# A change to a kernel

A Trainium2 kernel in raw Bass. Each change is traced through the code before it is run; then its result is given, and at the end why.

## The inputs

From the reference program:

~~~python
kernel_name = 'mk_recurrent_d1_jaxref_r8_3ba1ff'
~~~

The reference program's inputs, by name, type and shape:

~~~text
L0_attn_hidden_states: float32 [16, 256, 128]
L0_attn_w_dec_attn: float32 [128, 128]
L0_attn_w_out: float32 [128, 256]
L0_attn_b_out: float32 [128]
L0_ffn_wqkv: float32 [2, 128, 1536]
L0_ffn_q_scale: float32 [2, 64]
L0_ffn_k_scale: float32 [2, 64]
L0_ffn_wo: float32 [2, 512, 128]
L0_ffn_ln_g: float32 [2, 128]
L0_ffn_ln_b: float32 [2, 128]
L0_ffn_w1: float32 [2, 128, 682]
L0_ffn_b1: float32 [2, 682]
L0_ffn_w2: float32 [2, 341, 128]
L0_ffn_b2: float32 [2, 128]
~~~

## The kernel

This version passes the check below. Parts that the changes do not touch are left out, as marked.

~~~python
import numpy as np
import concourse.bass as bass
from concourse import mybir
from contextlib import ExitStack
F32 = mybir.dt.float32
BF16 = mybir.dt.bfloat16
ALU = mybir.AluOpType
ACT = mybir.ActivationFunctionType
AXX = mybir.AxisListType.X
P = 128
BATCH = 16
SEQ = 256
TPS = SEQ // P
NT = BATCH * TPS
D = 128
HALF = D // 2
LAYERS = 2
HEADS = 8
DH = 64
INNER = HEADS * DH
WIN = 64
NCH = INNER // P
HID = int(D * 4 * 2 / 3)
HC = 114
NHC = 3
HSIZE = [HC, HC, HID - 2 * HC]
EPS = 1e-5
MASKED = -(2.0 ** 126)
QK_SCALE = 8.0
def program(nc, x, w_dec, w_outT, b_out, wqkv, qk_scale, wo, ln_gb, w1, b1, w2, b2,
            rope, masks, identity, out):
    with ExitStack() as ctx:
        def sb(name, shape, dt=F32):
            return ctx.enter_context(nc.sbuf_tensor(name, shape, dt))
        def sem(name):
            return ctx.enter_context(nc.semaphore(name))
        x_in = sb("x_in", [P, NT, D])
        x_res = sb("x_res", [P, NT, D])
        s_all = sb("s_all", [P, NT, D])
        h_shift = sb("h_shift", [P, NT, HALF])
        ident = sb("ident", [P, P])
# ... lines 42 to 76 left out
        x_stage = sb("x_stage", [P, TPS, D])
        hT = sb("hT", [P, SEQ + 1])
        sq = sb("sq", [P, 2 * HEADS, DH])
        ssq = sb("ssq", [P, 2 * HEADS])
        ssq_c = sb("ssq_c", [P, 2 * HEADS])
        rnorm = sb("rnorm", [P, TPS, 2 * HEADS])
        qa = sb("qa", [P, INNER])
        qb = sb("qb", [P, INNER])
        qrot = sb("qrot", [P, INNER])
# ... lines 86 to 88 left out
        krot = sb("krot", [P, INNER])
        qT = sb("qT", [P, NCH, P])
        kT = sb("kT", [P, NCH, SEQ])
        v_sb = sb("v_sb", [P, TPS, INNER])
        v_mid = sb("v_mid", [P, INNER])
        smax = sb("smax", [P, 2, 4])
        nbias = sb("nbias", [P, 2, 4])
        prob = sb("prob", [P, 2, 4 * P])
        den = sb("den", [P, 2, 4])
        rden = sb("rden", [P, 2, 4])
        pT = sb("pT", [P, 2, 4 * P])
        o_sb = sb("o_sb", [P, INNER])
        oT = sb("oT", [P, NCH, P])
# ... lines 102 to 107 left out
        psum = ctx.enter_context(nc.psum_tensor("psum", [P, 8, 512], F32))
        B = [psum[:, i, :] for i in range(8)]
# ... lines 110 to 140 left out
        xT_ready = sem("xT_ready")
        hT_ready = sem("hT_ready")
        q_ready = sem("q_ready")
        k_ready = sem("k_ready")
        v_ready = sem("v_ready")
        sq_ready = sem("sq_ready")
# ... lines 147 to 149 left out
        qab_ready = sem("qab_ready")
        khat_ready = sem("khat_ready")
        kab_ready = sem("kab_ready")
        qrot_ready = sem("qrot_ready")
        krot_ready = sem("krot_ready")
        qT_ready = sem("qT_ready")
        qT_copied = sem("qT_copied")
        kT_ready = sem("kT_ready")
        kT_copied = sem("kT_copied")
        v_copied = sem("v_copied")
        vmid_ready = sem("vmid_ready")
        s_ready = sem("s_ready")
        smax_ready = sem("smax_ready")
        nbias_ready = sem("nbias_ready")
        p_ready = sem("p_ready")
        pTe_ready = sem("pTe_ready")
        pTe_copied = sem("pTe_copied")
        pTo_ready = sem("pTo_ready")
        pTo_copied = sem("pTo_copied")
        o_ready = sem("o_ready")
        rden_ready = sem("rden_ready")
        o_scaled = sem("o_scaled")
        oT_ready = sem("oT_ready")
        oT_copied = sem("oT_copied")
        y_ready = sem("y_ready")
        x_done = sem("x_done")
# ... lines 176 to 187 left out
        N_CONST = 15
        def tile(buf, n):
            return buf[:, bass.ds(n, 1), :].rearrange("p a d -> p (a d)")
        def pair(buf, s):
            return buf[:, bass.ds(TPS * s, TPS), :]
        def heads(ap):
            return ap.rearrange("p (h e) -> p h e", e=DH)
        def later(count):
            return not (isinstance(count, int) and count == 0)
        def swapped(ap):
            return ap.rearrange("p (h k e) -> p h k e", k=2, e=DH // 2)[:, :, ::-1, :]
        def table(i, t):
            return rope_l[:, i, t, :].unsqueeze(1).broadcast_to([P, HEADS, DH])
        def table2(i, t):
            return rope_l[:, i, t, :].rearrange("p (k e) -> p k e", k=2).unsqueeze(1).broadcast_to(
                [P, HEADS, 2, DH // 2])
        block = ctx.enter_context(nc.Block())
        @block.sync
        def _(sp):
            sp.dma_start(x_in[:], x.rearrange("(n p) d -> p n d", p=P)).then_inc(x_loaded, 16)
            loads = [
                (ident[:], identity), (mask_f32[:], masks), (rope_sb[:], rope), (w_dec_sb[:], w_dec),
                (w_out_sb[:], w_outT), (b_out_sb[:], b_out.partition_broadcast(P)),
                (qk_scale_sb[:], qk_scale.partition_broadcast(P)),
                (wqkv_sb[:, 0, :], wqkv[0]), (wqkv_sb[:, 1, :], wqkv[1]), (wo_sb[:, 0], wo[0]), (wo_sb[:, 1], wo[1]),
                (ln_sb[:], ln_gb), (b1_sb[:], b1), (w2_sb[:], w2), (b2_sb[:], b2.partition_broadcast(P)),
            ]
            assert len(loads) == N_CONST
            for dst, src in loads:
                sp.dma_start(dst, src).then_inc(const_loaded, 16)
            with sp.Fori(0, LAYERS) as l:
                sp.wait_ge(seq_done, l * BATCH + BATCH)
                sp.dma_start(w1_sb[:], w1[bass.ds(l, 1)].rearrange("a p f -> (a p) f")).then_inc(w1_loaded, 16)
                with sp.Fori(0, BATCH) as s:
                    m = l * BATCH + s
                    sp.wait_ge(shifted, m * 32 + 32)
                    sp.wait_ge(x_done, m * TPS + TPS)
                    sp.dma_start(h_shift[1:P, bass.ds(TPS * s, TPS), :],
                                 x_res[0:P - 1, bass.ds(TPS * s, TPS), HALF:D]).then_inc(shifted, 16)
                    sp.dma_start(h_shift[0:1, bass.ds(TPS * s + 1, 1), :],
                                 x_res[P - 1:P, bass.ds(TPS * s, 1), HALF:D]).then_inc(shifted, 16)
            for c in range(NT // 4):
                sp.wait_ge(fin_ready, c + 1)
                sp.dma_start(out.rearrange("(n p) d -> p n d", p=P)[:, 4 * c:4 * c + 4, :],
                             fin[:, c % 2, :].rearrange("p (n d) -> p n d", n=4)).then_inc(stored[c % 2], 16)
            for i in range(2):
                sp.wait_ge(stored[i], 16 * (NT // 8))
        @block.gpsimd
        def _(pool):
            pool.wait_ge(const_made, 3)
            def inverse_std(i):
                pool.wait_ge(var_made, i + 1)
                pool.tensor_tensor(rstd[:], var_eps[:], minus_half[:, 0:TPS], ALU.pow).then_inc(rstd_made, 1)
            with pool.Fori(0, BATCH) as s:
                inverse_std(s)
                pool.wait_ge(xn_ready, s + 1)
                pool.tensor_copy(pair(x_res, s), xn[:]).then_inc(xn_saved, 1)
            def inverse_norms(t, n):
                pool.wait_ge(ssq_ready, n + 1)
                pool.tensor_tensor(rnorm[:, t, :], ssq_c[:], minus_half[:], ALU.pow).then_inc(rnorm_ready, 1)
            def q_sum(n, first=False):
                pool.wait_ge(qab_ready, n + 1)
                if not first:
                    pool.wait_ge(qT_ready, n)
                pool.tensor_tensor(qrot[:], qa[:], qb[:], ALU.add).then_inc(qrot_ready, 1)
            def k_sum(n, first=False):
                pool.wait_ge(kab_ready, n + 1)
                if not first:
                    pool.wait_ge(kT_ready, n)
                pool.tensor_tensor(krot[:], ka[:], kb[:], ALU.add).then_inc(krot_ready, 1)
            with pool.Fori(0, LAYERS) as l:
                n0 = l * NT
                pool.wait_ge(seq_done, l * BATCH + BATCH)
                inverse_norms(0, n0)
                q_sum(n0, first=True)
                k_sum(n0, first=True)
                inverse_norms(1, n0 + 1)
                q_sum(n0 + 1)
                def attend(s, t, last):
                    n = n0 + TPS * s + t
                    if not (last and t):
                        k_sum(n + 1)
                    if not last:
                        inverse_norms(t, n + 2)
                        q_sum(n + 2)
                with pool.Fori(0, BATCH - 1) as s:
                    for t in range(TPS):
                        attend(s, t, False)
                for t in range(TPS):
                    attend(BATCH - 1, t, True)
                with pool.Fori(0, BATCH) as s:
                    m = l * BATCH + s
                    inverse_std(m + BATCH)
                    pool.wait_ge(hn_ready, m + 1)
                    pool.tensor_tensor(pair(x_res, s), pair(x_res, s),
                                       b2_sb[:, bass.ds(l, 1), :].broadcast_to([P, TPS, D]),
                                       ALU.add).then_inc(b2_added, 1)
            for c in range(NT // 4):
                g = gate[:, c % 2, :]
                pool.wait_ge(tanh_done, BATCH)
                pool.wait_ge(silu_ready, c + 1)
                pool.tensor_tensor(g, g, s_all[:, 4 * c:4 * c + 4, :].rearrange("p n d -> p (n d)"),
                                   ALU.mult).then_inc(gated, 1)
        @block.scalar
        def _(act):
            act.wait_ge(const_loaded, 16 * N_CONST)
            act.activation(mask_sb[:], mask_f32[:], ACT.Copy)
            act.activation(ident_bf[:], ident[:], ACT.Copy).then_inc(const_made, 1)
            def dec_transposed(s):
                act.wait_ge(xnT_ready, s + 1)
                act.activation(xnT[:], B[0][:, 0:SEQ], ACT.Copy).then_inc(xnT_copied, 1)
                act.wait_ge(dq_ready, s + 1)
                act.activation(dq[:], B[1][:, 0:SEQ], ACT.Copy).then_inc(dq_copied, 1)
# ... lines 301 to 307 left out
            def dec_rest(s):
                act.wait_ge(dctxT_ready, s + 1)
                act.activation(dctxT[:], B[5][:, 0:SEQ], ACT.Copy).then_inc(dctxT_copied, 1)
                act.wait_ge(seq_done, s + 1)
                act.activation(pair(s_all, s), pair(s_all, s), ACT.Tanh).then_inc(tanh_done, 1)
# ... lines 313 to 318 left out
            dec_rest(BATCH - 1)
            def stage(s, t, n):
                act.wait_ge(xT_ready, n - TPS + 1)
                act.activation(x_stage[:, t, :], tile(x_res, TPS * s + t), ACT.Copy).then_inc(x_staged, 1)
            def token_shift(t, n):
                act.wait_ge(xT_ready, n + 1)
                act.activation(hT[0:HALF, t * P:(t + 1) * P], B[5][0:HALF, 0:P], ACT.Copy)
                act.activation(hT[HALF:P, t * P + 1:(t + 1) * P + 1], B[5][HALF:P, 0:P],
                               ACT.Copy).then_inc(hT_ready, 1)
            def squares(n, first=False):
                if not first:
                    act.wait_ge(ssq_summed, n)
                act.wait_ge(q_ready, n + 1)
                act.activation(sq[:, 0:HEADS, :], heads(B[0]), ACT.Square).then_inc(sq_ready, 1)
                act.wait_ge(k_ready, n + 1)
                act.activation(sq[:, HEADS:2 * HEADS, :], heads(B[1]), ACT.Square).then_inc(sq_ready, 1)
            def values(t, n, vmid_count=None):
                act.wait_ge(v_ready, n + 1)
                if vmid_count is not None:
                    act.wait_ge(vmid_ready, vmid_count)
                act.activation(v_sb[:, t, :], B[2], ACT.Copy).then_inc(v_copied, 1)
            def q_transposed(n):
                act.wait_ge(qT_ready, n + 1)
                act.activation(qT[:].rearrange("p c n -> p (c n)"), B[6], ACT.Copy).then_inc(qT_copied, 1)
            def k_transposed(t, n):
                act.wait_ge(kT_ready, n + 1)
                act.activation(kT[:, :, t * P:(t + 1) * P], B[6].rearrange("p (c n) -> p c n", c=NCH),
                               ACT.Copy).then_inc(kT_copied, 1)
            def exps(t, n):
                for e in range(2):
                    act.wait_ge(nbias_ready, 2 * n + e + 1)
                    for j in range(4):
                        h = 2 * j + e
                        ins = act.activation(prob[:, e, j * P:(j + 1) * P], B[3 + e][:, j * P:(j + 1) * P], ACT.Exp,
                                             bias=nbias[:, e, j:j + 1], scale=rnorm[:, t, h:h + 1],
                                             accum_out=den[:, e, j:j + 1])
                    ins.then_inc(p_ready, 1)
            with act.Fori(0, LAYERS) as l:
                n0 = l * NT
                act.wait_ge(xn_saved, BATCH)
                act.wait_ge(seq_done, l * BATCH + BATCH)
                act.activation(x_stage[:], x_res[:, 0:TPS, :], ACT.Copy).then_inc(x_staged, TPS)
                token_shift(0, n0)
                squares(n0, first=True)
                values(0, n0)
                token_shift(1, n0 + 1)
                q_transposed(n0)
                k_transposed(0, n0)
                squares(n0 + 1)
                values(1, n0 + 1)
                def attend(s, t, last):
                    n = n0 + TPS * s + t
                    if not last:
                        stage(s + 1, t, n + 2)
                        token_shift(t, n + 2)
                    exps(t, n)
                    act.wait_ge(pTo_ready, n + 1)
                    act.activation(pT[:, 1, :], B[5], ACT.Copy).then_inc(pTo_copied, 1)
                    if not last:
                        squares(n + 2)
                    if not (last and t):
                        q_transposed(n + 1)
                    if not last:
                        values(t, n + 2, l * BATCH + s + 1 if t == 0 else None)
                    act.wait_ge(oT_ready, n + 1)
                    act.activation(oT[:].rearrange("p c n -> p (c n)"), B[5], ACT.Copy).then_inc(oT_copied, 1)
                    if not (last and t):
                        k_transposed(1 - t, n + 1)
                with act.Fori(0, BATCH - 1) as s:
                    for t in range(TPS):
                        attend(s, t, False)
                for t in range(TPS):
                    attend(BATCH - 1, t, True)
                def gelus(m):
                    for j in range(NHC):
                        act.wait_ge(up_ready, m * NHC + j + 1)
                        H = HSIZE[j]
                        act.activation(gl[0:H, j, :], B[j][0:H, SEQ:2 * SEQ], ACT.Gelu,
                                       bias=b1_l[0:H, NHC + j:NHC + j + 1]).then_inc(gelu_ready, 1)
                gelus(l * BATCH)
                with act.Fori(1, BATCH) as s:
# ... lines 400 to 407 left out
        def _(dve):
# ... lines 409 to 413 left out
            def norm_scale(dst, src, t, inc=None):
                ins = dve.tensor_scalar(dst, src, mean_var[:, t, 0:1], rstd[:, t:t + 1], ALU.subtract, ALU.mult)
                if inc is not None:
                    ins.then_inc(inc, 1)
# ... lines 418 to 433 left out
            def dec_saves(s):
                dve.wait_ge(u_ready, s + 1)
                dve.tensor_tensor(pair(s_all, s), B[6][:, 0:SEQ].rearrange("p (t d) -> p t d", t=TPS),
                                  b_out_sb[:].unsqueeze(1).broadcast_to([P, TPS, D]), ALU.add).then_inc(u_saved, 1)
# ... lines 438 to 456 left out
            def dec_out(s):
                dve.wait_ge(u_saved, s + 1)
                dve.wait_ge(dout_ready, s + 1)
                dve.tensor_tensor(pair(s_all, s), B[7][:, 0:SEQ].rearrange("p (t d) -> p t d", t=TPS), pair(s_all, s),
                                  ALU.add).then_inc(seq_done, 1)
            dec_stats(0)
            dec_norm(0)
# ... lines 464 to 468 left out
            def dec_turn(s, ahead):
                dec_rest(s, ahead)
                if ahead:
                    dec_max(s + 1)
                dec_out(s)
                if ahead > 1:
                    dec_norm(s + 2)
                if ahead > 2:
                    dec_stats(s + 3)
            with dve.Fori(0, BATCH - 3) as s:
                dec_turn(s, 3)
            for s in range(BATCH - 3, BATCH):
                dec_turn(s, BATCH - 1 - s)
            def sums(n, first=False):
                dve.wait_ge(sq_ready, 2 * n + 2)
                if not first:
                    dve.wait_ge(rnorm_ready, n)
                dve.tensor_reduce(ssq[:], sq[:], AXX, ALU.add).then_inc(ssq_summed, 1)
                dve.wait_ge(ssq_summed, n + 1)
                dve.tensor_scalar(ssq_c[:], ssq[:], 1e-24, None, ALU.max).then_inc(ssq_ready, 1)
            def rope_q(t, n, first=False):
                if not first:
                    dve.wait_ge(qrot_ready, n)
                dve.wait_ge(q_ready, n + 1)
                dve.tensor_tensor(heads(qa[:]), heads(B[0]), table(0, t), ALU.mult)
                dve.tensor_tensor(qb[:].rearrange("p (h k e) -> p h k e", k=2, e=DH // 2), swapped(B[0]),
                                  table2(1, t), ALU.mult).then_inc(qab_ready, 1)
            def rope_k(t, n, first=False):
                dve.wait_ge(rnorm_ready, n + 1)
                dve.wait_ge(k_ready, n + 1)
                dve.tensor_tensor(heads(khat[:]), heads(B[1]),
                                  rnorm[:, t, HEADS:2 * HEADS].unsqueeze(2).broadcast_to([P, HEADS, DH]),
                                  ALU.mult).then_inc(khat_ready, 1)
                dve.wait_ge(khat_ready, n + 1)
                if not first:
                    dve.wait_ge(krot_ready, n)
                dve.tensor_tensor(heads(ka[:]), heads(khat[:]), table(2, t), ALU.mult)
                dve.tensor_tensor(kb[:].rearrange("p (h k e) -> p h k e", k=2, e=DH // 2), swapped(khat[:]),
                                  table2(3, t), ALU.mult).then_inc(kab_ready, 1)
            def middle_values(n):
                dve.wait_ge(v_copied, n + 1)
                dve.tensor_copy(v_mid[0:WIN, :], v_sb[0:WIN, 1, :])
                dve.tensor_copy(v_mid[WIN:P, :], v_sb[WIN:P, 0, :]).then_inc(vmid_ready, 1)
            def maxima(t, n):
                for e in range(2):
                    dve.wait_ge(s_ready, 2 * n + e + 1)
                    dve.tensor_reduce(smax[:, e, :], B[3 + e].rearrange("p (j k) -> p j k", j=4), AXX,
                                      ALU.max).then_inc(smax_ready, 1)
                    dve.wait_ge(smax_ready, 2 * n + e + 1)
                    dve.scalar_tensor_tensor(out=nbias[:, e, :], in0=smax[:, e, :], scalar=-1.0,
                                             in1=rnorm[:, t, e:HEADS:2], op0=ALU.mult,
                                             op1=ALU.mult).then_inc(nbias_ready, 1)
            with dve.Fori(0, LAYERS) as l:
                n0 = l * NT
                dve.wait_ge(seq_done, l * BATCH + BATCH)
# ... lines 524 to 526 left out
                dve.tensor_copy(ln_l[:], tile(ln_sb, l))
                dve.tensor_copy(b1_l[:], tile(b1_sb, l)).then_inc(tables_ready, 1)
                dve.wait_ge(tables_ready, l + 1)
                sums(n0, first=True)
                rope_q(0, n0, first=True)
                rope_k(0, n0, first=True)
                sums(n0 + 1)
                rope_q(1, n0 + 1)
                def attend(s, t, last):
                    n = n0 + TPS * s + t
                    maxima(t, n)
                    if not (last and t):
                        rope_k(1 - t, n + 1)
                    if t == 0:
                        middle_values(n + 1)
                    dve.wait_ge(pTe_ready, n + 1)
                    dve.tensor_copy(pT[:, 0, :], B[6]).then_inc(pTe_copied, 1)
                    dve.wait_ge(p_ready, 2 * n + 2)
                    dve.reciprocal(rden[:], den[:]).then_inc(rden_ready, 1)
                    dve.wait_ge(rden_ready, n + 1)
                    dve.wait_ge(o_ready, n + 1)
                    dve.tensor_tensor(o_sb[:].rearrange("p (j e d) -> p j e d", e=2, d=DH),
                                      B[7].rearrange("p (j e d) -> p j e d", e=2, d=DH),
                                      rden[:].rearrange("p e j -> p j e").unsqueeze(3).broadcast_to([P, 4, 2, DH]),
                                      ALU.mult).then_inc(o_scaled, 1)
                    if not last:
                        sums(n + 2)
                        rope_q(t, n + 2)
                    dve.wait_ge(y_ready, n + 1)
                    xt = tile(x_res, TPS * s + t)
                    dve.tensor_tensor(xt, B[7][:, 0:D], xt, ALU.add).then_inc(x_done, 1)
                with dve.Fori(0, BATCH - 1) as s:
                    for t in range(TPS):
                        attend(s, t, False)
                for t in range(TPS):
                    attend(BATCH - 1, t, True)
                def norm(s, m):
                    dve.wait_ge(shifted, 32 * m + 64)
                    dve.wait_ge(x_done, TPS * m + TPS)
                    for t in range(TPS):
                        dve.bn_stats(stats[:, t, 0:6], x_res[:, bass.ds(TPS * s + t, 1), 0:HALF].rearrange("p a d -> p (a d)"))
                        ins = dve.bn_stats(stats[:, t, 6:12], tile(h_shift, TPS * s + t))
                    dve.drain()
                    for t in range(TPS):
                        ins = dve.bn_aggr(mean_var[:, t, :], stats[:, t, :])
                    ins.then_inc(aggregated, 1)
                    dve.wait_ge(aggregated, BATCH + m + 1)
                    dve.tensor_scalar(var_eps[:], mean_var[:, :, 1], EPS, None, ALU.add).then_inc(var_made, 1)
                def norm_apply(s, m, first=False):
                    dve.wait_ge(rstd_made, BATCH + m + 1)
                    if not first:
# ... lines 578 to 586 left out
                def hidden(m):
                    for j in range(NHC):
                        H = HSIZE[j]
# ... lines 590 to 602 left out
                def turn(s, ahead):
                    m = l * BATCH + s
                    if ahead > 0:
                        norm_apply(s + 1, m + 1)
                    hidden(m)
                    if ahead > 0:
                        normed(m + 1)
                    if ahead > 1:
                        norm(s + 2, m + 2)
                    added(s, m)
# ... lines 613 to 624 left out
        def _(pe):
# ... lines 626 to 678 left out
            dec_scores(0)
            def dec_turn(s, last):
                if not last:
                    dec_transpose(s + 1)
                dec_p_transpose(s)
                if not last:
                    dec_project(s + 1)
                dec_context(s)
                if not last:
                    dec_scores(s + 1)
                dec_c_transpose(s)
                dec_output(s)
            with pe.Fori(0, BATCH - 1) as s:
                dec_turn(s, False)
            dec_turn(BATCH - 1, True)
            def x_transpose(t, n):
                pe.wait_ge(x_staged, n + 1)
                pe.transpose(B[5][:, 0:P], x_stage[:, t, :], ident[:]).then_inc(xT_ready, 1)
            def project(l, t, i, bank_free, ready, n, first=False):
                if not first:
                    pe.wait_ge(bank_free, n)
                pe.matmul(B[i], hT[:, t * P:(t + 1) * P],
                          wqkv_sb[:, bass.ds(l, 1), i * INNER:(i + 1) * INNER].rearrange("p a f -> p (a f)"),
                          start=True, stop=True).then_inc(ready, 1)
            def project_qk(l, t, n, first=False):
                pe.wait_ge(hT_ready, n + 1)
                project(l, t, 0, qab_ready, q_ready, n, first)
                project(l, t, 1, khat_ready, k_ready, n, first)
            def project_v(l, t, n, first=False):
                project(l, t, 2, v_copied, v_ready, n, first)
            def transpose4(bank, src, inc):
                for c in range(4):
                    ins = pe.transpose(bank[:, c * P:(c + 1) * P], src[:, c * P:(c + 1) * P], ident[:])
                ins.then_inc(inc, 1)
            def q_transpose(n):
                pe.wait_ge(qrot_ready, n + 1)
                transpose4(B[6], qrot, qT_ready)
            def k_transpose(n):
                pe.wait_ge(krot_ready, n + 1)
                pe.wait_ge(qT_copied, n + 1)
                transpose4(B[6], krot, kT_ready)
            def scores(t, n, e):
                pe.wait_ge(kT_copied, n + 1)
                r = slice(e * DH, (e + 1) * DH)
                S = B[3 + e]
                pe.matmul(S, ident_bf[:], win_mask[t], start=True, stop=False, skip_group_check=True)
                for j in range(4):
                    o = slice(j * P, (j + 1) * P)
                    if t == 0:
                        ins = pe.matmul(S[:, o], qT[r, j, :], kT[r, j, 0:P], start=False, stop=j == 3,
                                        skip_group_check=True)
                    else:
                        pe.matmul(S[0:WIN, o].rearrange("p (w k) -> p w k", w=2), qT[r, j, 0:WIN],
                                  kT[r, j, :].rearrange("p (w k) -> p w k", k=WIN)[:, 2:0:-1, :], start=False,
                                  stop=j == 3, skip_group_check=True)
                        ins = pe.matmul(S[WIN:P, o], qT[r, j, WIN:P], kT[r, j, P:2 * P], start=False, stop=j == 3,
                                        skip_group_check=True)
                ins.then_inc(s_ready, 1)
            def apply_values(t, n, s_count):
                pe.wait_ge(p_ready, 2 * n + 1)
                transpose4(B[6], prob[:, 0, :], pTe_ready)
                pe.wait_ge(p_ready, 2 * n + 2)
                transpose4(B[5], prob[:, 1, :], pTo_ready)
                pe.wait_ge(v_copied, n + 1)
                if t:
                    pe.wait_ge(vmid_ready, s_count)
                for e in range(2):
                    pe.wait_ge((pTe_copied, pTo_copied)[e], n + 1)
                    for j in range(4):
                        h = slice((2 * j + e) * DH, (2 * j + e + 1) * DH)
                        pe.matmul(B[7][0:WIN, h], pT[:, e, j * P:j * P + WIN], (v_mid if t else v_sb[:, 0, :])[:, h],
                                  start=True, stop=True)
                        ins = pe.matmul(B[7][WIN:P, h], pT[:, e, j * P + WIN:(j + 1) * P], v_sb[:, t, h],
                                        start=True, stop=True)
                ins.then_inc(o_ready, 1)
            def output(l, n):
                pe.wait_ge(oT_copied, n + 1)
                for c in range(NCH):
                    ins = pe.matmul(B[7][:, 0:D], oT[:, c, :],
                                    wo_sb[:, bass.ds(l, 1), c, :].rearrange("p a d -> p (a d)"), start=c == 0,
                                    stop=c == NCH - 1)
                ins.then_inc(y_ready, 1)
            with pe.Fori(0, LAYERS) as l:
                n0 = l * NT
                pe.wait_ge(seq_done, l * BATCH + BATCH)
                x_transpose(0, n0)
                project_qk(l, 0, n0, first=True)
                project_v(l, 0, n0, first=True)
                x_transpose(1, n0 + 1)
                q_transpose(n0)
                k_transpose(n0)
                project_qk(l, 1, n0 + 1)
                project_v(l, 1, n0 + 1)
                def attend(s, t, last):
                    n = n0 + TPS * s + t
                    scores(t, n, 0)
                    if not last:
                        x_transpose(t, n + 2)
                    scores(t, n, 1)
                    if not last:
                        project_qk(l, t, n + 2)
                    apply_values(t, n, l * BATCH + s + 1)
                    if not (last and t):
                        q_transpose(n + 1)
                    if not last:
                        project_v(l, t, n + 2)
                    pe.wait_ge(o_scaled, n + 1)
                    transpose4(B[5], o_sb, oT_ready)
                    if not (last and t):
                        k_transpose(n + 1)
                    output(l, n)
                with pe.Fori(0, BATCH - 1) as s:
                    for t in range(TPS):
                        attend(s, t, False)
                for t in range(TPS):
                    attend(BATCH - 1, t, True)
                def hn_transpose(m):
                    pe.wait_ge(hn_ready, m + 1)
                    for t in range(TPS):
                        ins = pe.transpose(B[6][:, t * P:(t + 1) * P], hn[:, t, :], ident[:])
                    ins.then_inc(hnT_ready, 1)
                def up(m):
                    pe.wait_ge(hnT_copied, m + 1)
                    for j in range(NHC):
                        H = HSIZE[j]
# ... lines 804 to 807 left out
                def down(m):
                    pe.wait_ge(seq_done, BATCH + m)
                    for j in range(NHC):
                        H = HSIZE[j]
# ... lines 812 to 829 left out
    first = np.block([[causal, none], [band, causal]])
# ... lines 831 to 843 left out
    scale = base[None, :] ** power[:, None]
    scale = np.concatenate([scale, scale], axis=-1)
# ... lines 846 to 851 left out
def kernel(**inputs):
# ... lines 853 to 880 left out
    aps = [nc.dram_tensor(k, v.shape, mybir.dt.from_np(v.dtype), kind="ExternalInput").ap() for k, v in arrays.items()]
    out = nc.dram_tensor("out", (BATCH * SEQ, D), F32, kind="ExternalOutput").ap()
# ... lines 883 to 886 left out
~~~

## The check

Each version is built for the chip and then run in the instruction-level simulator with its race detector on. The run must end, and the outputs must be finite and agree with the reference within bounds. A version can fail by a data race, a semaphore race, a deadlock, NaN or inf, wrong values, a read of memory that it has not written, or a refusal by the build. The simulator fills memory that was never written with NaN and refuses most reads of bytes that still belong to an earlier tile.

## Change 1, to the kernel above

~~~diff
--- before.py
+++ after.py
@@ -201,6 +201,17 @@
         def table2(i, t):
             return rope_l[:, i, t, :].rearrange("p (k e) -> p k e", k=2).unsqueeze(1).broadcast_to(
                 [P, HEADS, 2, DH // 2])
+        def pipeline(engine, turn):
+            turn(-2, 1, {3})
+            turn(-1, 0, {2, 3, 4})
+            turn(-1, 1, {1, 2, 3, 4})
+            with engine.Fori(0, BATCH - TPS) as s:
+                for t in range(TPS):
+                    turn(s, t, {0, 1, 2, 3, 4})
+            turn(BATCH - 2, 0, {0, 1, 2, 3})
+            turn(BATCH - 2, 1, {0, 1, 2})
+            turn(BATCH - 1, 0, {0, 1})
+            turn(BATCH - 1, 1, {0})
         block = ctx.enter_context(nc.Block())
         @block.sync
         def _(sp):
@@ -242,15 +253,17 @@
                 inverse_std(s)
                 pool.wait_ge(xn_ready, s + 1)
                 pool.tensor_copy(pair(x_res, s), xn[:]).then_inc(xn_saved, 1)
-            def inverse_norms(t, n):
+            def inverse_norms(t, n, first):
                 pool.wait_ge(ssq_ready, n + 1)
+                if not first:
+                    pool.wait_ge(p_ready, 2 * n - 2)
                 pool.tensor_tensor(rnorm[:, t, :], ssq_c[:], minus_half[:], ALU.pow).then_inc(rnorm_ready, 1)
-            def q_sum(n, first=False):
+            def q_sum(n, first):
                 pool.wait_ge(qab_ready, n + 1)
                 if not first:
                     pool.wait_ge(qT_ready, n)
                 pool.tensor_tensor(qrot[:], qa[:], qb[:], ALU.add).then_inc(qrot_ready, 1)
-            def k_sum(n, first=False):
+            def k_sum(n, first):
                 pool.wait_ge(kab_ready, n + 1)
                 if not first:
                     pool.wait_ge(kT_ready, n)
@@ -258,23 +271,14 @@
             with pool.Fori(0, LAYERS) as l:
                 n0 = l * NT
                 pool.wait_ge(seq_done, l * BATCH + BATCH)
-                inverse_norms(0, n0)
-                q_sum(n0, first=True)
-                k_sum(n0, first=True)
-                inverse_norms(1, n0 + 1)
-                q_sum(n0 + 1)
-                def attend(s, t, last):
+                def turn(s, t, steps):
                     n = n0 + TPS * s + t
-                    if not (last and t):
-                        k_sum(n + 1)
-                    if not last:
-                        inverse_norms(t, n + 2)
-                        q_sum(n + 2)
-                with pool.Fori(0, BATCH - 1) as s:
-                    for t in range(TPS):
-                        attend(s, t, False)
-                for t in range(TPS):
-                    attend(BATCH - 1, t, True)
+                    if 2 in steps:
+                        inverse_norms(t, n + 2, first=0 not in steps)
+                        k_sum(n + 2, first=1 not in steps)
+                    if 3 in steps:
+                        q_sum(n + 3, first=2 not in steps)
+                pipeline(pool, turn)
                 with pool.Fori(0, BATCH) as s:
                     m = l * BATCH + s
                     inverse_std(m + BATCH)
@@ -322,73 +326,67 @@
                 act.activation(x_stage[:, t, :], tile(x_res, TPS * s + t), ACT.Copy).then_inc(x_staged, 1)
             def token_shift(t, n):
                 act.wait_ge(xT_ready, n + 1)
-                act.activation(hT[0:HALF, t * P:(t + 1) * P], B[5][0:HALF, 0:P], ACT.Copy)
-                act.activation(hT[HALF:P, t * P + 1:(t + 1) * P + 1], B[5][HALF:P, 0:P],
+                act.activation(hT[0:HALF, t * P:(t + 1) * P], B[0][0:HALF, 0:P], ACT.Copy)
+                act.activation(hT[HALF:P, t * P + 1:(t + 1) * P + 1], B[0][HALF:P, 0:P],
                                ACT.Copy).then_inc(hT_ready, 1)
-            def squares(n, first=False):
+            def squares(n, i, first):
                 if not first:
                     act.wait_ge(ssq_summed, n)
-                act.wait_ge(q_ready, n + 1)
-                act.activation(sq[:, 0:HEADS, :], heads(B[0]), ACT.Square).then_inc(sq_ready, 1)
-                act.wait_ge(k_ready, n + 1)
-                act.activation(sq[:, HEADS:2 * HEADS, :], heads(B[1]), ACT.Square).then_inc(sq_ready, 1)
-            def values(t, n, vmid_count=None):
+                act.wait_ge((q_ready, k_ready)[i], n + 1)
+                act.activation(sq[:, i * HEADS:(i + 1) * HEADS, :], heads(B[i]), ACT.Square).then_inc(sq_ready, 1)
+            def values(t, n, first, vmid_count):
                 act.wait_ge(v_ready, n + 1)
-                if vmid_count is not None:
-                    act.wait_ge(vmid_ready, vmid_count)
+                if not first:
+                    act.wait_ge(o_ready, n - 1)
+                    if t == 0:
+                        act.wait_ge(vmid_ready, vmid_count)
                 act.activation(v_sb[:, t, :], B[2], ACT.Copy).then_inc(v_copied, 1)
             def q_transposed(n):
                 act.wait_ge(qT_ready, n + 1)
                 act.activation(qT[:].rearrange("p c n -> p (c n)"), B[6], ACT.Copy).then_inc(qT_copied, 1)
             def k_transposed(t, n):
                 act.wait_ge(kT_ready, n + 1)
-                act.activation(kT[:, :, t * P:(t + 1) * P], B[6].rearrange("p (c n) -> p c n", c=NCH),
+                act.activation(kT[:, :, t * P:(t + 1) * P], B[5].rearrange("p (c n) -> p c n", c=NCH),
                                ACT.Copy).then_inc(kT_copied, 1)
-            def exps(t, n):
-                for e in range(2):
-                    act.wait_ge(nbias_ready, 2 * n + e + 1)
-                    for j in range(4):
-                        h = 2 * j + e
-                        ins = act.activation(prob[:, e, j * P:(j + 1) * P], B[3 + e][:, j * P:(j + 1) * P], ACT.Exp,
-                                             bias=nbias[:, e, j:j + 1], scale=rnorm[:, t, h:h + 1],
-                                             accum_out=den[:, e, j:j + 1])
-                    ins.then_inc(p_ready, 1)
+            def exps(t, n, e):
+                act.wait_ge(nbias_ready, 2 * n + e + 1)
+                for j in range(4):
+                    h = 2 * j + e
+                    ins = act.activation(prob[:, e, j * P:(j + 1) * P], B[3 + e][:, j * P:(j + 1) * P], ACT.Exp,
+                                         bias=nbias[:, e, j:j + 1], scale=rnorm[:, t, h:h + 1],
+                                         accum_out=den[:, e, j:j + 1])
+                ins.then_inc(p_ready, 1)
             with act.Fori(0, LAYERS) as l:
                 n0 = l * NT
                 act.wait_ge(xn_saved, BATCH)
                 act.wait_ge(seq_done, l * BATCH + BATCH)
                 act.activation(x_stage[:], x_res[:, 0:TPS, :], ACT.Copy).then_inc(x_staged, TPS)
-                token_shift(0, n0)
-                squares(n0, first=True)
-                values(0, n0)
-                token_shift(1, n0 + 1)
-                q_transposed(n0)
-                k_transposed(0, n0)
-                squares(n0 + 1)
-                values(1, n0 + 1)
-                def attend(s, t, last):
+                def turn(s, t, steps):
                     n = n0 + TPS * s + t
-                    if not last:
-                        stage(s + 1, t, n + 2)
-                        token_shift(t, n + 2)
-                    exps(t, n)
-                    act.wait_ge(pTo_ready, n + 1)
-                    act.activation(pT[:, 1, :], B[5], ACT.Copy).then_inc(pTo_copied, 1)
-                    if not last:
-                        squares(n + 2)
-                    if not (last and t):
-                        q_transposed(n + 1)
-                    if not last:
-                        values(t, n + 2, l * BATCH + s + 1 if t == 0 else None)
-                    act.wait_ge(oT_ready, n + 1)
-                    act.activation(oT[:].rearrange("p c n -> p (c n)"), B[5], ACT.Copy).then_inc(oT_copied, 1)
-                    if not (last and t):
-                        k_transposed(1 - t, n + 1)
-                with act.Fori(0, BATCH - 1) as s:
-                    for t in range(TPS):
-                        attend(s, t, False)
-                for t in range(TPS):
-                    attend(BATCH - 1, t, True)
+                    u = 1 - t
+                    if 0 in steps:
+                        act.wait_ge(pTo_ready, n + 1)
+                        act.activation(pT[:, 1, :], B[5], ACT.Copy).then_inc(pTo_copied, 1)
+                    if 3 in steps:
+                        token_shift(u, n + 3)
+                    if 1 in steps:
+                        exps(u, n + 1, 0)
+                        exps(u, n + 1, 1)
+                    if 3 in steps:
+                        squares(n + 3, 0, first=2 not in steps)
+                    if 0 in steps:
+                        act.wait_ge(oT_ready, n + 1)
+                        act.activation(oT[:].rearrange("p c n -> p (c n)"), B[5], ACT.Copy).then_inc(oT_copied, 1)
+                    if 2 in steps:
+                        values(t, n + 2, first=0 not in steps, vmid_count=l * BATCH + s + 1)
+                    if 3 in steps:
+                        squares(n + 3, 1, first=2 not in steps)
+                    if 4 in steps:
+                        stage(s + 2, t, n + 4)
+                    if 2 in steps:
+                        q_transposed(n + 2)
+                        k_transposed(t, n + 2)
+                pipeline(act, turn)
                 def gelus(m):
                     for j in range(NHC):
                         act.wait_ge(up_ready, m * NHC + j + 1)
@@ -479,26 +477,27 @@
                 dec_turn(s, 3)
             for s in range(BATCH - 3, BATCH):
                 dec_turn(s, BATCH - 1 - s)
-            def sums(n, first=False):
+            def sums(n, first):
                 dve.wait_ge(sq_ready, 2 * n + 2)
                 if not first:
                     dve.wait_ge(rnorm_ready, n)
                 dve.tensor_reduce(ssq[:], sq[:], AXX, ALU.add).then_inc(ssq_summed, 1)
                 dve.wait_ge(ssq_summed, n + 1)
                 dve.tensor_scalar(ssq_c[:], ssq[:], 1e-24, None, ALU.max).then_inc(ssq_ready, 1)
-            def rope_q(t, n, first=False):
+            def rope_q(t, n, first):
+                dve.wait_ge(q_ready, n + 1)
                 if not first:
                     dve.wait_ge(qrot_ready, n)
-                dve.wait_ge(q_ready, n + 1)
                 dve.tensor_tensor(heads(qa[:]), heads(B[0]), table(0, t), ALU.mult)
                 dve.tensor_tensor(qb[:].rearrange("p (h k e) -> p h k e", k=2, e=DH // 2), swapped(B[0]),
                                   table2(1, t), ALU.mult).then_inc(qab_ready, 1)
-            def rope_k(t, n, first=False):
+            def normed_k(t, n):
                 dve.wait_ge(rnorm_ready, n + 1)
                 dve.wait_ge(k_ready, n + 1)
                 dve.tensor_tensor(heads(khat[:]), heads(B[1]),
                                   rnorm[:, t, HEADS:2 * HEADS].unsqueeze(2).broadcast_to([P, HEADS, DH]),
                                   ALU.mult).then_inc(khat_ready, 1)
+            def rope_k(t, n, first):
                 dve.wait_ge(khat_ready, n + 1)
                 if not first:
                     dve.wait_ge(krot_ready, n)
@@ -509,15 +508,14 @@
                 dve.wait_ge(v_copied, n + 1)
                 dve.tensor_copy(v_mid[0:WIN, :], v_sb[0:WIN, 1, :])
                 dve.tensor_copy(v_mid[WIN:P, :], v_sb[WIN:P, 0, :]).then_inc(vmid_ready, 1)
-            def maxima(t, n):
-                for e in range(2):
-                    dve.wait_ge(s_ready, 2 * n + e + 1)
-                    dve.tensor_reduce(smax[:, e, :], B[3 + e].rearrange("p (j k) -> p j k", j=4), AXX,
-                                      ALU.max).then_inc(smax_ready, 1)
-                    dve.wait_ge(smax_ready, 2 * n + e + 1)
-                    dve.scalar_tensor_tensor(out=nbias[:, e, :], in0=smax[:, e, :], scalar=-1.0,
-                                             in1=rnorm[:, t, e:HEADS:2], op0=ALU.mult,
-                                             op1=ALU.mult).then_inc(nbias_ready, 1)
+            def maxima(t, n, e):
+                dve.wait_ge(s_ready, 2 * n + e + 1)
+                dve.tensor_reduce(smax[:, e, :], B[3 + e].rearrange("p (j k) -> p j k", j=4), AXX,
+                                  ALU.max).then_inc(smax_ready, 1)
+                dve.wait_ge(smax_ready, 2 * n + e + 1)
+                dve.scalar_tensor_tensor(out=nbias[:, e, :], in0=smax[:, e, :], scalar=-1.0,
+                                         in1=rnorm[:, t, e:HEADS:2], op0=ALU.mult,
+                                         op1=ALU.mult).then_inc(nbias_ready, 1)
             with dve.Fori(0, LAYERS) as l:
                 n0 = l * NT
                 dve.wait_ge(seq_done, l * BATCH + BATCH)
@@ -527,39 +525,40 @@
                 dve.tensor_copy(ln_l[:], tile(ln_sb, l))
                 dve.tensor_copy(b1_l[:], tile(b1_sb, l)).then_inc(tables_ready, 1)
                 dve.wait_ge(tables_ready, l + 1)
-                sums(n0, first=True)
-                rope_q(0, n0, first=True)
-                rope_k(0, n0, first=True)
-                sums(n0 + 1)
-                rope_q(1, n0 + 1)
-                def attend(s, t, last):
+                def turn(s, t, steps):
                     n = n0 + TPS * s + t
-                    maxima(t, n)
-                    if not (last and t):
-                        rope_k(1 - t, n + 1)
-                    if t == 0:
-                        middle_values(n + 1)
-                    dve.wait_ge(pTe_ready, n + 1)
-                    dve.tensor_copy(pT[:, 0, :], B[6]).then_inc(pTe_copied, 1)
-                    dve.wait_ge(p_ready, 2 * n + 2)
-                    dve.reciprocal(rden[:], den[:]).then_inc(rden_ready, 1)
-                    dve.wait_ge(rden_ready, n + 1)
-                    dve.wait_ge(o_ready, n + 1)
-                    dve.tensor_tensor(o_sb[:].rearrange("p (j e d) -> p j e d", e=2, d=DH),
-                                      B[7].rearrange("p (j e d) -> p j e d", e=2, d=DH),
-                                      rden[:].rearrange("p e j -> p j e").unsqueeze(3).broadcast_to([P, 4, 2, DH]),
-                                      ALU.mult).then_inc(o_scaled, 1)
-                    if not last:
-                        sums(n + 2)
-                        rope_q(t, n + 2)
-                    dve.wait_ge(y_ready, n + 1)
-                    xt = tile(x_res, TPS * s + t)
-                    dve.tensor_tensor(xt, B[7][:, 0:D], xt, ALU.add).then_inc(x_done, 1)
-                with dve.Fori(0, BATCH - 1) as s:
-                    for t in range(TPS):
-                        attend(s, t, False)
-                for t in range(TPS):
-                    attend(BATCH - 1, t, True)
+                    u = 1 - t
+                    if 0 in steps:
+                        dve.wait_ge(p_ready, 2 * n + 2)
+                        dve.reciprocal(rden[:], den[:]).then_inc(rden_ready, 1)
+                        dve.wait_ge(pTe_ready, n + 1)
+                        dve.tensor_copy(pT[:, 0, :], B[6]).then_inc(pTe_copied, 1)
+                    if 1 in steps:
+                        maxima(u, n + 1, 0)
+                    if 2 in steps:
+                        normed_k(t, n + 2)
+                    if 1 in steps:
+                        maxima(u, n + 1, 1)
+                    if 0 in steps:
+                        dve.wait_ge(rden_ready, n + 1)
+                        dve.wait_ge(o_ready, n + 1)
+                        dve.tensor_tensor(o_sb[:].rearrange("p (j e d) -> p j e d", e=2, d=DH),
+                                          B[7].rearrange("p (j e d) -> p j e d", e=2, d=DH),
+                                          rden[:].rearrange("p e j -> p j e").unsqueeze(3).broadcast_to([P, 4, 2, DH]),
+                                          ALU.mult).then_inc(o_scaled, 1)
+                    if 2 in steps:
+                        rope_k(t, n + 2, first=1 not in steps)
+                    if 3 in steps:
+                        rope_q(u, n + 3, first=2 not in steps)
+                    if 0 in steps:
+                        dve.wait_ge(y_ready, n + 1)
+                        xt = tile(x_res, TPS * s + t)
+                        dve.tensor_tensor(xt, B[7][:, 0:D], xt, ALU.add).then_inc(x_done, 1)
+                    if 3 in steps:
+                        sums(n + 3, first=2 not in steps)
+                    if 2 in steps and t == 1:
+                        middle_values(n + 2)
+                pipeline(dve, turn)
                 def norm(s, m):
                     dve.wait_ge(shifted, 32 * m + 64)
                     dve.wait_ge(x_done, TPS * m + TPS)
@@ -691,33 +690,22 @@
             with pe.Fori(0, BATCH - 1) as s:
                 dec_turn(s, False)
             dec_turn(BATCH - 1, True)
-            def x_transpose(t, n):
+            def x_transpose(t, n, first):
                 pe.wait_ge(x_staged, n + 1)
-                pe.transpose(B[5][:, 0:P], x_stage[:, t, :], ident[:]).then_inc(xT_ready, 1)
-            def project(l, t, i, bank_free, ready, n, first=False):
                 if not first:
-                    pe.wait_ge(bank_free, n)
+                    pe.wait_ge(qab_ready, n)
+                    pe.wait_ge(sq_ready, 2 * n - 1)
+                pe.transpose(B[0][:, 0:P], x_stage[:, t, :], ident[:]).then_inc(xT_ready, 1)
+            def project(l, t, i, ready):
                 pe.matmul(B[i], hT[:, t * P:(t + 1) * P],
                           wqkv_sb[:, bass.ds(l, 1), i * INNER:(i + 1) * INNER].rearrange("p a f -> p (a f)"),
                           start=True, stop=True).then_inc(ready, 1)
-            def project_qk(l, t, n, first=False):
-                pe.wait_ge(hT_ready, n + 1)
-                project(l, t, 0, qab_ready, q_ready, n, first)
-                project(l, t, 1, khat_ready, k_ready, n, first)
-            def project_v(l, t, n, first=False):
-                project(l, t, 2, v_copied, v_ready, n, first)
             def transpose4(bank, src, inc):
                 for c in range(4):
                     ins = pe.transpose(bank[:, c * P:(c + 1) * P], src[:, c * P:(c + 1) * P], ident[:])
                 ins.then_inc(inc, 1)
-            def q_transpose(n):
-                pe.wait_ge(qrot_ready, n + 1)
-                transpose4(B[6], qrot, qT_ready)
-            def k_transpose(n):
-                pe.wait_ge(krot_ready, n + 1)
+            def scores(t, n, e):
                 pe.wait_ge(qT_copied, n + 1)
-                transpose4(B[6], krot, kT_ready)
-            def scores(t, n, e):
                 pe.wait_ge(kT_copied, n + 1)
                 r = slice(e * DH, (e + 1) * DH)
                 S = B[3 + e]
@@ -735,10 +723,6 @@
                                         skip_group_check=True)
                 ins.then_inc(s_ready, 1)
             def apply_values(t, n, s_count):
-                pe.wait_ge(p_ready, 2 * n + 1)
-                transpose4(B[6], prob[:, 0, :], pTe_ready)
-                pe.wait_ge(p_ready, 2 * n + 2)
-                transpose4(B[5], prob[:, 1, :], pTo_ready)
                 pe.wait_ge(v_copied, n + 1)
                 if t:
                     pe.wait_ge(vmid_ready, s_count)
@@ -761,37 +745,48 @@
             with pe.Fori(0, LAYERS) as l:
                 n0 = l * NT
                 pe.wait_ge(seq_done, l * BATCH + BATCH)
-                x_transpose(0, n0)
-                project_qk(l, 0, n0, first=True)
-                project_v(l, 0, n0, first=True)
-                x_transpose(1, n0 + 1)
-                q_transpose(n0)
-                k_transpose(n0)
-                project_qk(l, 1, n0 + 1)
-                project_v(l, 1, n0 + 1)
-                def attend(s, t, last):
+                def turn(s, t, steps):
                     n = n0 + TPS * s + t
-                    scores(t, n, 0)
-                    if not last:
-                        x_transpose(t, n + 2)
-                    scores(t, n, 1)
-                    if not last:
-                        project_qk(l, t, n + 2)
-                    apply_values(t, n, l * BATCH + s + 1)
-                    if not (last and t):
-                        q_transpose(n + 1)
-                    if not last:
-                        project_v(l, t, n + 2)
-                    pe.wait_ge(o_scaled, n + 1)
-                    transpose4(B[5], o_sb, oT_ready)
-                    if not (last and t):
-                        k_transpose(n + 1)
-                    output(l, n)
-                with pe.Fori(0, BATCH - 1) as s:
-                    for t in range(TPS):
-                        attend(s, t, False)
-                for t in range(TPS):
-                    attend(BATCH - 1, t, True)
+                    u = 1 - t
+                    if 2 in steps:
+                        if 1 in steps:
+                            pe.wait_ge(v_copied, n + 2)
+                        project(l, t, 2, v_ready)
+                    if 0 in steps:
+                        if 1 in steps:
+                            pe.wait_ge(qT_copied, n + 2)
+                        pe.wait_ge(p_ready, 2 * n + 1)
+                        transpose4(B[6], prob[:, 0, :], pTe_ready)
+                        if 1 in steps:
+                            pe.wait_ge(kT_copied, n + 2)
+                        pe.wait_ge(p_ready, 2 * n + 2)
+                        transpose4(B[5], prob[:, 1, :], pTo_ready)
+                    if 1 in steps:
+                        scores(u, n + 1, 0)
+                    if 3 in steps:
+                        x_transpose(u, n + 3, first=2 not in steps)
+                    if 1 in steps:
+                        scores(u, n + 1, 1)
+                    if 0 in steps:
+                        apply_values(t, n, l * BATCH + s + 1)
+                    if 3 in steps:
+                        pe.wait_ge(hT_ready, n + 4)
+                        project(l, u, 0, q_ready)
+                    if 0 in steps:
+                        pe.wait_ge(o_scaled, n + 1)
+                        transpose4(B[5], o_sb, oT_ready)
+                    if 3 in steps:
+                        if 2 in steps:
+                            pe.wait_ge(khat_ready, n + 3)
+                        project(l, u, 1, k_ready)
+                    if 0 in steps:
+                        output(l, n)
+                    if 2 in steps:
+                        pe.wait_ge(qrot_ready, n + 3)
+                        transpose4(B[6], qrot, qT_ready)
+                        pe.wait_ge(krot_ready, n + 3)
+                        transpose4(B[5], krot, kT_ready)
+                pipeline(pe, turn)
                 def hn_transpose(m):
                     pe.wait_ge(hn_ready, m + 1)
                     for t in range(TPS):
~~~

### Trace

1. The hunks, in order.
- Helper `pipeline`: calls `turn(s, t, steps)` from (-2,1) to (15,1), with a `Fori` over 14 values of s.
- Pool: `inverse_norms` gains a `p_ready` wait; `k_sum`/`q_sum` are reordered.
- ACT: `token_shift` reads B[0] instead of B[5]; `squares` is split by half; `values` waits on `o_ready`; `k_transposed` reads B[5]; `exps` is split by e.
- DVE: `normed_k` is split from `rope_k`; `maxima` is split; `rope_q` now runs before `sums`; `middle_values` moves to turns with t == 1.
- PE: `x_transpose` writes B[0] with two new waits; K transposes go to B[5]; bank waits become inline.

2. Trip counts. (-2,1) gives n = n0-3, so step 3 handles tile n0 with u = 0. (-1,0) gives step 2 tile n0, step 3 tile n0+1 and step 4 tile n0+2 through `stage(1, 0, n0+2)`. (-1,1) gives step 1 tile n0. The loop ends at n = n0+27, staging n0+31. (14,0) does step 3 for n0+31, (14,1) step 2 for n0+31, (15,0) step 1 for n0+31, and (15,1) step 0 for n0+31. Steps 0 to 3 each get 32 tiles. Negative n appears only inside wait sums such as n+3+1; all are positive where used. The `x_res` index in `stage` uses s+2 >= 1.

3. Does B[0] survive its new double use? `x_transpose(u, n+3)` waits `qab_ready` n+3 (`rope_q(n+2)` done) and `sq_ready` 2n+5. Tile n+2's first half is increment 2(n+2)+1 = 2n+5, so both readers are done. The Q projection then waits `hT_ready` n+4, after both halves of `token_shift`. The first tile of a layer relies on `seq_done` and on `x_staged`, issued by ACT after its own wait. Closed for writes.

4. hT slots. `token_shift(0, n+3)` also writes upper column 128, which tile n+2 reads as its first column. Q and K of n+2 ran in the prior turn, and V of n+2 is issued at the head of turn n, before `x_transpose(n+3)`. The Trainium skill says matmuls complete in program order on TensorE (TensorE: Matmul & The Clock Gate), so `xT_ready` covers all three.

5. B[1] and B[2]. K of n+3 waits `khat_ready` n+3. `normed_k(n+2)` itself waited `rnorm_ready` n+3, behind `sums` and `sq_ready` 2n+6, so ACT's square of B[1] is done too. V of n+2 waits `v_copied` n+2, the copy of tile n+1.

6. B[6] in turn n. Prob transposes wait `qT_copied` n+2; Q transposes of n+2 follow `apply_values`, which waited `pTe_copied` n+1. In (-1,1), where step 0 is absent, `scores(0, n0, 0)` waits `qT_copied` n0+1. In (15,0) the wait is n0+32, given by tile n0+31. Clean.

7. B[5] in turn n: `kT_copied` n+2 before prob 1, `pTo_copied` n+1 before the o transposes, `oT_copied` n+1 in `output` before the K transposes. Each writer has a wait on the previous reader.

8. B[7]. `apply_values(n)` overwrites columns that the residual add of n-1 read. `pTe_copied` n+1 comes from a DVE copy issued after that add on a strict FIFO engine. `output` follows PE's `o_scaled` wait. B[3]/B[4]: scores of n+1 follow the waits `p_ready` 2n+1 and 2n+2.

9. kT and qT. `k_transposed(0, n+2)` overwrites columns 64 to 127 read by `scores(1, n+1)`. Its `kT_ready` n+3 is issued after those scores. qT is ordered the same way through `qT_ready` n+3.

10. rnorm. The slot for n+2 was last read by `exps(n)`; the call argument is n+2, so the wait is 2(n+2)-2 = 2n+2, both halves of n. Reads by `maxima(n)` precede through `nbias_ready`.

11. den, prob, nbias. `exps(n+1, 0)` overwrites den; it waits `nbias_ready` 2n+3, which DVE gives after `reciprocal(n)`. prob 0 is transposed before `scores(n+1, 0)`, and that feeds the same chain. nbias is rewritten only after `s_ready`, behind the PE `p_ready` waits.

12. v_sb and v_mid. `values(t, n+2)` waits `o_ready` n+1. At t = 0 it also waits `vmid_ready` l*16+s+1; the count is 1 after turn (-1,1), matching s = 0. `middle_values(n+2)` overwrites v_mid only after `v_copied` n+3, behind `o_ready` n+1 with t = 1, the last v_mid reader. There are 16 calls per layer, the last at (14,1).

13. Deadlock, steady turn. Start with turn n-1 complete. Pool inverts n+2 (`ssq_ready` n+3 given). PE does V, prob transposes, scores 0, `x_transpose` (`x_staged` n+4 from the prior turn) and scores 1. ACT copies pT and shifts. DVE does maxima, `normed_k`, maxima. PE applies and does Q of n+3. DVE scales o. ACT finishes exps and squares 0, then copies oT. PE does K and output. DVE `rope_k` needs `krot_ready` n+2, already given; then `rope_q`. Pool `k_sum(n+2)` needs `kT_ready` n+2, given. DVE adds x, then `sums(n+3)` needs `sq_ready` 2n+8, given after K. PE transposes Q (`qrot_ready` n+3, prior turn) and K. Pool `q_sum(n+3)` gets `qT_ready` n+3. No cycle.

14. Prologue. (-2,1): Pool `q_sum(n0)` has first True. (-1,0): `khat_ready` n0+1 needs rnorm of n0, from Pool in the same turn, whose `sums(n0)` was done in (-2,1). No cycle.

15. Buffers around Pool. qa/qb rewritten after `qrot_ready` n+3; ka/kb after `krot_ready` n+2; ssq_c after `rnorm_ready` n+3; sq after `ssq_summed` n+3. All single-producer semaphores, so no foreign increment meets a wait.

16. Does moving `rope_q` before `sums` lose an order? Formerly `sums` waited for both squares before DVE read B[0]. Now ACT's Square of B[0] and DVE's `rope_q` both start from the same `q_ready` n+4, with nothing between them. They only read, and no value depends on their order. The Trainium skill (PSUM — Partial Sum Buffer) states that ScalarE and VectorE reads of one bank and quadrant at once collide on the chip, reads against reads included. As a memory race it is read against read; as a bank conflict it is real on silicon. Whether this simulator's detector reports it is not settled by any printed line. This remains open.

17. Weighing. Write/read orderings, counts and liveness all close. The riskiest new access is PE's `x_transpose` into B[0], closed by `pe.wait_ge(sq_ready, 2 * n - 1)` beside the `qab_ready` wait. The one remaining exposure is the unordered pair of B[0] reads, which would show as a bank conflict if read pairs are checked. The forecast is a pass, with that as the leading doubt.

Verdict before the run: it passes the check (chance of passing: 64 in 100).

### Result

The version failed with a data race.

~~~text
PsumBankConflict: PSUM bank conflict (core 0): Activation READ(psum) and the earlier DVE READ(psum) both use PSUM bank 0, partitions 0-31, and nothing orders them: the earlier instruction is DVE instruction #251 and engine Activation is only synchronized with DVE instructions through #243.
Prior Instruction I-982 : DVE TensorTensor out=[dt.float32@qb_set:[[512, 128], [1, 512]]] in=[dt.float32@psum_set+32:[[4096, 128], [64, 8], [-32, 2], [1, 32]], dt.float32@rope_l_set+128:[[512, 128], [0, 8], [1, 64]]] op=AluOpType.mult  update:S[qab_ready]++1
Current Instruction I-412 : ACT Activation wait:S[q_ready]>=R[Activation_tmp_406] out=[dt.float32@sq_set:[[1024, 128], [1, 512]]] in=[dt.float32@psum_set:[[4096, 128], [1, 512]], 0, 1, 0] func=ActivationFunctionType.Square  update:S[sq_ready]++1
~~~

## Trying a fix

Step 16 found this fault: ACT's Square (I-412) and `rope_q`'s swapped multiply (I-982), both reading bank 0, are the message's unordered pair. DVE #251 lies beyond ACT's #243. Moving `rope_q` ahead of `sums` lost the order; `rope_q` needs its own tile's first `sq_ready` count, `2 * n + 1`.

~~~diff
--- before.py
+++ after.py
@@ -487,4 +487,5 @@
             def rope_q(t, n, first):
                 dve.wait_ge(q_ready, n + 1)
+                dve.wait_ge(sq_ready, 2 * n + 1)
                 if not first:
                     dve.wait_ge(qrot_ready, n)
~~~

Count `2 * n + 1` is tile n's first Square, so both B[0] multiplies follow it. The uncounted second Square increments later on the same engine, which is safe. ACT reaches that Square after `exps`, whose maxima DVE issues earlier, so no cycle appears. B[1] is ordered through `rnorm_ready`, and B[3] and B[4] through `nbias_ready`. The added wait makes no new value; a fault hidden behind the first, perhaps in a left-out line, is the main doubt. Chance of passing: 89 in 100.

The patched version passed the check.

The pass confirms that the added `sq_ready` wait orders DVE's reads of B[0] behind ACT's first Square of the tile, and the check reported no second fault behind it; the patched version was not run on a chip. The patch cures the fault. It gives up only the unordered start of these two reads, and the rest of the reordered pipeline stays. The kept `q_ready` wait is implied by the new one.

## Why change 1 failed

The rule comes from the message: two engines' reads of one PSUM bank on the same partitions need an order.

Before the change, `sums(n)` ran ahead of `rope_q(n)` on DVE, and its `dve.wait_ge(sq_ready, 2 * n + 2)` held DVE until both squares were done.

A chip would be harmed if the reads overlap. The Trainium skill (PSUM — Partial Sum Buffer) reports that ScalarE and VectorE reads overlapping on one bank and quadrant raise `PSUM_COLLISION` and mostly return wrong data. This kernel on a chip: not run.

The trace in hindsight. Step 16 reached the exact pair: "ACT's Square of B[0] and DVE's `rope_q` both start from the same `q_ready` n+4, with nothing between them." It even cited the rule that reads against reads collide. Its error was to leave the matter open as a doubt about the detector, and step 17 then forecast a pass. The check's failure list names a data race, and the result shows that its detector reports a PSUM bank conflict between two unordered reads as one.

Its phrase "no value depends on their order" is false on a chip if the reads overlap, since colliding reads mostly get wrong data.

Step 3 tested B[0] only for overwrites, not for two readers. A comparison with B[1] would have helped: `normed_k` waits for `rnorm_ready`, which follows `sums` and so both squares. B[0] lost the equivalent protection when `rope_q` moved ahead of `sums`. The counts in steps 3 and 5 hold, and the patched version passed with one more wait in `rope_q`.

To carry over. When a reorder moves a PSUM reader ahead of a neighbour that held an extra wait, list every other engine's accesses to that bank and find the chain of waits that orders each pair on the same 32-partition quadrant, reads against reads included.
